# Reordered side-work schedule with row maxima two quads ahead, a new Vector lag rule, and the V bias moved past the softmax

A Trainium2 kernel in raw Bass, reviewed for correctness before it was run.

## The reference

~~~python
import numpy as np
import jax
import jax.numpy as jnp
def _softmax(x, axis=-1):
    return jax.nn.softmax(x, axis=axis)
def _gelu(x):
    return jax.nn.gelu(x, approximate=True)
def _silu(x):
    return jax.nn.silu(x)
def _sigmoid(x):
    return jax.nn.sigmoid(x)
def _layernorm(x, axis=-1, eps=1e-05):
    m = jnp.mean(x, axis=axis, keepdims=True)
    v = jnp.var(x, axis=axis, keepdims=True)
    return (x - m) / jnp.sqrt(v + eps)
def _scatter_add(tgt, idx, src, axis=0):
    return tgt.at[idx].add(src)
def _segment_sum(src, seg, n):
    return jax.ops.segment_sum(src, seg, n)
kernel_name = 'mk_seq_postln_d1_jaxref_r4_4be0c8'
def setup_inputs(seed: int=0):
    np.random.seed(seed)
    _w = jnp.asarray
    def _L0_attn_setup():
        import jax, jax.numpy as jnp
        import numpy as np
        D_MODEL = 256
        NHEAD = 16
        WIN = 128
        key = jax.random.key(seed)
        k0, k1, k2 = jax.random.split(key, 3)
        B, S = (4, 1024)
        x = jax.random.normal(k0, (B, S, D_MODEL), dtype=jnp.float32)
        Wqkv = jax.random.normal(k1, (D_MODEL, 3 * D_MODEL), dtype=jnp.float32) * 0.02
        bqkv = jnp.zeros((3 * D_MODEL,), dtype=jnp.float32)
        Wout = jax.random.normal(k2, (D_MODEL, D_MODEL), dtype=jnp.float32) * 0.02
        bout = jnp.zeros((D_MODEL,), dtype=jnp.float32)
        return {'x': x, 'Wqkv': Wqkv, 'bqkv': bqkv, 'Wout': Wout, 'bout': bout}
    _L0_attn_in = _L0_attn_setup()
    def _L0_ffn_setup():
        import jax, jax.numpy as jnp
        import numpy as np
        EPS = 1e-05
        def _quantize(W):
            gamma = jnp.mean(jnp.abs(W))
            return jnp.clip(jnp.round(W / (gamma + EPS)), -1.0, 1.0)
        key = jax.random.key(seed)
        k_x, k_w1, k_b1, k_w2, k_b2 = jax.random.split(key, 5)
        n_embd = 256
        d_ff = 4 * n_embd
        B, S = (4, 1024)
        bound1 = 1.0 / np.sqrt(n_embd)
        bound2 = 1.0 / np.sqrt(d_ff)
        x = jax.random.normal(k_x, (B, S, n_embd), dtype=jnp.float32)
        W1 = jax.random.uniform(k_w1, (d_ff, n_embd), jnp.float32, -bound1, bound1)
        b1 = jax.random.uniform(k_b1, (d_ff,), jnp.float32, -bound1, bound1)
        W2 = jax.random.uniform(k_w2, (n_embd, d_ff), jnp.float32, -bound2, bound2)
        b2 = jax.random.uniform(k_b2, (n_embd,), jnp.float32, -bound2, bound2)
        return {'x': x, 'W1': W1, 'b1': b1, 'W2': W2, 'b2': b2}
    _L0_ffn_in = _L0_ffn_setup()
    _d = {'L0_attn_x': _L0_attn_in['x'], 'L0_attn_Wqkv': _L0_attn_in['Wqkv'], 'L0_attn_bqkv': _L0_attn_in['bqkv'], 'L0_attn_Wout': _L0_attn_in['Wout'], 'L0_attn_bout': _L0_attn_in['bout'], 'L0_ffn_W1': _L0_ffn_in['W1'], 'L0_ffn_b1': _L0_ffn_in['b1'], 'L0_ffn_W2': _L0_ffn_in['W2'], 'L0_ffn_b2': _L0_ffn_in['b2']}
    _x0 = _d['L0_attn_x']
    _d['L0_attn_x'] = jax.random.normal(jax.random.fold_in(jax.random.key(seed), 1), (16, 512, 256), dtype=_x0.dtype)
    del _x0
    return _d
def reference(L0_attn_x, L0_attn_Wqkv, L0_attn_bqkv, L0_attn_Wout, L0_attn_bout, L0_ffn_W1, L0_ffn_b1, L0_ffn_W2, L0_ffn_b2):
    def _L0_attn_ref(x, Wqkv, bqkv, Wout, bout):
        import jax, jax.numpy as jnp
        import numpy as np
        D_MODEL = 256
        NHEAD = 16
        WIN = 128
        B, S, dm = x.shape
        H, W = (NHEAD, WIN)
        Dh = dm // H
        nb = S // W
        qkv = (x @ Wqkv + bqkv).reshape(B, S, 3, H, Dh)
        q = qkv[:, :, 0].transpose(0, 2, 1, 3)
        k = qkv[:, :, 1].transpose(0, 2, 1, 3)
        v = qkv[:, :, 2].transpose(0, 2, 1, 3)
        qb = q.reshape(B, H, nb, W, Dh)
        kb = k.reshape(B, H, nb, W, Dh)
        vb = v.reshape(B, H, nb, W, Dh)
        kp = jnp.pad(kb, ((0, 0), (0, 0), (1, 1), (0, 0), (0, 0)))
        vp = jnp.pad(vb, ((0, 0), (0, 0), (1, 1), (0, 0), (0, 0)))
        kwin = jnp.concatenate([kp[:, :, :-2], kp[:, :, 1:-1], kp[:, :, 2:]], axis=3)
        vwin = jnp.concatenate([vp[:, :, :-2], vp[:, :, 1:-1], vp[:, :, 2:]], axis=3)
        scale = jnp.float32(1.0 / np.sqrt(dm))
        scores = jnp.einsum('bhnqd,bhnkd->bhnqk', qb, kwin) * scale
        n = jnp.arange(nb)[:, None, None]
        i = jnp.arange(W)[None, :, None]
        j = jnp.arange(3 * W)[None, None, :]
        qpos = n * W + i
        kpos = n * W - W + j
        mask = (jnp.abs(kpos - qpos) <= W) & (kpos >= 0) & (kpos < S)
        scores = jnp.where(mask[None, None], scores, jnp.float32(-1e+30))
        attn = jax.nn.softmax(scores, axis=-1)
        out = jnp.einsum('bhnqk,bhnkd->bhnqd', attn, vwin)
        out = out.reshape(B, H, S, Dh).transpose(0, 2, 1, 3).reshape(B, S, dm)
        return out @ Wout + bout
    def _L0_ffn_ref(x, W1, b1, W2, b2):
        import jax, jax.numpy as jnp
        import numpy as np
        EPS = 1e-05
        def _quantize(W):
            gamma = jnp.mean(jnp.abs(W))
            return jnp.clip(jnp.round(W / (gamma + EPS)), -1.0, 1.0)
        Wq1 = _quantize(W1)
        Wq2 = _quantize(W2)
        h = jax.nn.relu(jnp.einsum('bsd,fd->bsf', x, Wq1) + b1)
        out = jnp.einsum('bsf,df->bsd', h, Wq2) + b2
        return out
    x = L0_attn_x
    x = _layernorm(x + _L0_attn_ref(x, L0_attn_Wqkv, L0_attn_bqkv, L0_attn_Wout, L0_attn_bout), axis=-1)
    x = _layernorm(x + _L0_ffn_ref(x, L0_ffn_W1, L0_ffn_b1, L0_ffn_W2, L0_ffn_b2), axis=-1)
    return x
_drawn_inputs = setup_inputs
def setup_inputs(seed=0):
    import zlib
    import numpy as np
    out = dict(_drawn_inputs(seed))
    spreads = {'L0_attn_bqkv': (0.0, 0.1), 'L0_attn_bout': (0.0, 0.1)}
    factors = {'L0_attn_Wqkv': 8.0, 'L0_ffn_b1': 21.92, 'L0_ffn_b2': 64.0}
    for name, (base, spread) in spreads.items():
        noise = np.random.default_rng([zlib.crc32(name.encode()), seed]).standard_normal(out[name].shape)
        drawn = base * np.exp(spread * noise) if base else spread * noise
        out[name] = jnp.asarray(drawn.astype(out[name].dtype))
    for name, factor in factors.items():
        out[name] = (out[name] * factor).astype(out[name].dtype)
    return out
~~~

## The kernel before

This version passed the check below.

Parts that the change does not touch are left out, as marked.

~~~python
from contextlib import ExitStack
import concourse.bass as bass
from concourse import mybir
F32 = mybir.dt.float32
F32R = mybir.dt.float32r
BF16 = mybir.dt.bfloat16
ALU = mybir.AluOpType
ACT = mybir.ActivationFunctionType
P = 128
B, S, D = 16, 512, 256
H, DH, W = 16, 16, 128
FF = 1024
NB = S // W
KC = D // P
FC = FF // P
QUADS = H // 4
TB = S // P
EPS = 1e-5
SCALE = 1.0 / 16.0
MASKED = -1e30
POOL_CONSTANTS = 9
PCOL = {1: (0, 384, 0, 384), 2: (768, 384, 128, 384), 3: (1536, 512, 256, 256), 0: (1792, 512, 0, 256)}
PW = 2560
SIDE = [
    [("qk", 0), "pva", "pvb", "ut", ("qk", 1), ("ot", 0), ("ot", 1), ("vp", 0), "nmt", ("op", 0), ("op", 1), "ln1"],
    [("vp", 1), "pva", "pvb", "ut", ("qk", 2), "x1", ("x1t", 0), ("x1t", 1), ("qk", 3), "nmt", ("f1", 0, 0),
     ("f1", 0, 1)],
    [("f1", 0, 2), ("f1", 0, 3), "pva", "pvb", "ut", "xs", ("f2", 0), "nmt", ("ln2", 0), ("f1", 1, 0)],
    [("f1", 1, 1), ("f1", 1, 2), "pva", ("out", 0), ("f1", 1, 3), "pvb", "ut", "nmt", ("f2", 1), ("ln2", 1),
     ("out", 1)],
]
COST = {"qk": (3072, 6), "vp": (3072, 12), "op": (3072, 12), "ut": (1024, 4), "ot": (1024, 4), "x1t": (1024, 4),
        "nmt": (800, 4), "f1": (2560, 10), "f2": (8192, 32), "pva": (3200, 2), "pvb": (3200, 2)}
SCORE_UNITS, MAX_UNITS = 12, 16
LAGGING = {"qk", "ot", "x1t", "f1"}
N_SHARED = 3
USES_BANK = {"ut", "qk", "ot", "op", "vp", "x1t", "f1", "f2", "nmt"}
POST = {"ot", "op", "ln1", "x1", "x1t", "f1", "f2", "ln2", "out"}
def name_of(step):
    return step if isinstance(step, str) else step[0]
def banks():
    out, n = {}, 0
    for v in range(QUADS):
        for step in SIDE[v]:
            if name_of(step) in USES_BANK:
                out[(v, step)] = n % N_SHARED
                n += 1
    assert n % N_SHARED == 0
    return out
def weave():
    out = []
    for v in range(QUADS):
        total = sum(COST.get(name_of(s), (0, 0))[0] for s in SIDE[v])
        before_nmt = sum(COST.get(name_of(s), (0, 0))[0] for s in SIDE[v][:SIDE[v].index("nmt")])
        units = [((i + 0.5) / SCORE_UNITS * total, "scores", i) for i in range(SCORE_UNITS)]
        units += [((i + 0.5) / MAX_UNITS * before_nmt * 0.97, "max", i) for i in range(MAX_UNITS)]
        units.sort()
        at, slot = 0, []
        for s in SIDE[v]:
            cost, places = COST.get(name_of(s), (0, 0))
            slot.append([(int((pos - at) / cost * places), kind, i)
                         for pos, kind, i in units if cost and at <= pos < at + cost])
            at += cost
        out.append(slot)
    return out
BANK = banks()
WOVEN = weave()
def stages(at):
    if at is None:
        return True, True, True, True
    return 0 <= at < B, 1 <= at <= B, 0 <= at + 1 < B, 0 <= at + 2 < B
def row_of(v, step, at):
    attn, post, nxt, nxt2 = stages(at)
    name = name_of(step)
    if name in POST:
        return (-1, None) if post else None
    if name in ("qk", "vp"):
        return (1, None) if nxt else None
    if name == "xs":
        return (2, None) if nxt2 else None
    if name == "nmt":
        return max_quad(v, at)
    if v == 0:
        return (-1, 3) if post else None
    return (0, v - 1) if attn else None
def max_quad(v, at):
    attn, _, nxt, _ = stages(at)
    if v < 3:
        return (0, v + 1) if attn else None
    return (1, 0) if nxt else None
def dve_order(v):
    out, late = [], None
    for step, woven in zip(SIDE[v], WOVEN[v]):
        for _, kind, i in woven:
            if kind == "max":
                out.append(("max", i))
                if late is not None:
                    out.append(("side", late))
                    late = None
        if late is not None:
            out.append(("side", late))
            late = None
        if name_of(step) in LAGGING:
            late = step
        else:
            out.append(("side", step))
    return out + ([("side", late)] if late is not None else [])
def steps(eng, step):
    for at in (-2, -1, 0):
        step(at, at)
    with eng.Fori(1, B - 2) as b:
        step(b, None)
    for at in (B - 2, B - 1, B):
        step(at, at)
def in_register(eng, count):
    if isinstance(count, int):
        return count
    reg = eng.alloc_register()
    eng.reg_mov(reg, count)
    return eng.snap(reg)
def postln_layer(nc, xT, x, wqkv, bqk, bv, wout, bout, w1T, b1, w2T, b2, out):
    ctx = ExitStack()
    with ctx:
        def sb(name, shape, dt=F32):
            return ctx.enter_context(nc.sbuf_tensor(name, shape, dt))
        def sem(name):
            return ctx.enter_context(nc.semaphore(name))
        WQKV = [sb("wqkv_hi", [P, KC, 3 * D], F32R), sb("wqkv_lo", [P, KC, 3 * D], F32R)]
        WOUT = [sb("wout_hi", [P, KC, D], F32R), sb("wout_lo", [P, KC, D], F32R)]
        W1Q = sb("w1q", [P, KC, FF], F32R)
        W2Q = sb("w2q", [P, FC, D], F32R)
        B1 = sb("b1_rows", [2, FF], F32R)
        ONES2 = sb("ones_rows", [2, S // 2], F32R)
        BQK = sb("bqk", [P, 4])
        BV = sb("bv_rep", [P, D])
        BOUT = sb("bout_rep", [P, D])
        B2 = sb("b2_rep", [P, D])
        IDN = sb("identity", [P, P])
        ONES = sb("ones", [P, P])
        BAND = sb("band", [P, 3 * W])
        XRAW = sb("x_raw", [P, KC, S])
        XT = [sb("xT_hi", [P, KC, S], F32R), sb("xT_lo", [P, KC, S], F32R)]
        QK = [[sb(f"qk{j}_hi", [P, S], F32R), sb(f"qk{j}_lo", [P, S], F32R)] for j in range(4)]
        SQ = sb("q_stack", [P, 8, S], F32R)
        SK = sb("k_stack", [P, 8, S], F32R)
        VN = sb("v_next", [P, TB, D])
        VAUG = sb("v_aug", [P, QUADS, TB, 4, 32])
        PR = sb("probs", [P, 2, 2, PW])
        U = sb("u", [P, S])
        RC = sb("recip", [P, TB * 4])
        ON = sb("o_norm", [P, TB, D])
        OT = [sb("oT_hi", [P, KC, S], F32R), sb("oT_lo", [P, KC, S], F32R)]
        Y = sb("y", [P, TB, D])
        X1 = sb("x1", [P, TB, D])
        X1T = [sb("x1T_hi", [P, KC, S], F32R), sb("x1T_lo", [P, KC, S], F32R)]
        HID = [sb("hid_hi", [P, FC, S // 2], F32R), sb("hid_lo", [P, FC, S // 2], F32R)]
        B1R = X1[0:1].rearrange("p t d -> p (t d)")
        RMAX = sb("rmax", [P, NB, 4])
        NM = sb("neg_max", [P, NB, 2, 4])
        NMT = sb("neg_maxT", [8, S], F32R)
        ST = sb("ln_stats", [P, TB, 6])
        MV1 = sb("ln1_mv", [P, TB, 2])
        MV2 = sb("ln2_mv", [P, TB, 2])
        VE = sb("var_eps", [P, TB])
        HALF = sb("minus_half", [P, TB])
        RS1 = sb("ln1_rstd", [P, TB])
        RS2 = sb("ln2_rstd", [P, TB])
        ABS = sb("abs_sums", [P, 2])
        THR = sb("thresholds", [P, 4])
        def bank(name):
            return ctx.enter_context(nc.psum_tensor(name, [P, 512], F32))
        PST = [bank("st_a"), bank("st_b")]
        PMX = [bank("mx_a"), bank("mx_b")]
        PUP = bank("pv")
        PG = [bank(f"shared{n}") for n in range(N_SHARED)]
        PRF = [PR[:, i].rearrange("p g w -> p (g w)") for i in range(2)]
        W1RAW = PRF[0][:, 0:KC * FF].rearrange("p (c n) -> p c n", c=KC)
        W2RAW = PRF[0][:, KC * FF:KC * FF + FC * D].rearrange("p (c n) -> p c n", c=FC)
        WQRAW = PRF[1][:, 0:KC * 3 * D].rearrange("p (c n) -> p c n", c=KC)
        WORAW = PRF[1][:, KC * 3 * D:KC * 4 * D].rearrange("p (c n) -> p c n", c=KC)
        QTMP = PRF[1][:, KC * 4 * D:KC * 4 * D + KC * FF].rearrange("p (c n) -> p c n", c=KC)
# ... lines 182 to 217 left out
        s_otf = sem("oT_full")
        s_oth = sem("oT_hi_done")
        s_otl = sem("oT_lo_done")
        s_xr = sem("x_residual_in")
# ... lines 222 to 240 left out
        s_rs2 = sem("ln2_rstd_done")
        s_o = sem("out_done")
        s_od = sem("out_stored")
        block = ctx.enter_context(nc.Block())
        @block.sync
        def _(sp):
            sp.dma_start(WQRAW, wqkv.rearrange("(c p) n -> p c n", p=P)).then_inc(s_wq, 16)
            sp.dma_start(WORAW, wout.rearrange("(c p) n -> p c n", p=P)).then_inc(s_wq, 16)
            sp.dma_start(BQK[:, :], bqk).then_inc(s_small, 16)
            sp.dma_start(BV[:, :], bv[None, :].to_broadcast([P, D])).then_inc(s_small, 16)
            sp.dma_start(BOUT[:, :], bout[None, :].to_broadcast([P, D])).then_inc(s_small, 16)
            sp.dma_start(B2[:, :], b2[None, :].to_broadcast([P, D])).then_inc(s_small, 16)
            sp.dma_start(B1R, b1[None, :]).then_inc(s_small, 16)
            sp.dma_start(W1RAW, w1T.rearrange("(c p) n -> p c n", p=P)).then_inc(s_w12, 16)
            sp.dma_start(W2RAW, w2T.rearrange("(c p) n -> p c n", p=P)).then_inc(s_w12, 16)
            sp.wait_ge(s_wsplit_l, 3)
            sp.dma_start(B1[1:2, :].bitcast(F32), Y[0:1, :, :].rearrange("p t d -> p (t d)")).then_inc(s_small, 16)
            sp.wait_ge(s_small, 96)
            sp.wait_ge(s_const, POOL_CONSTANTS)
            def stack(r, v, first):
                c, ih = v // 2, v % 2
                sp.wait_ge(s_qkh, 4 * r + 2 * c + 2)
                sp.wait_ge(s_qkl, 4 * r + 2 * c + 2)
                if not first:
                    sp.wait_ge(s_stf, 12 * (4 * r - 4 + v) + 12)
                half = slice(64 * ih, 64 * ih + 64)
                heads = slice(4 * ih, 4 * ih + 4)
                for dst, j, terms in ((SQ, 2 * c, (0, 1, 0)), (SK, 2 * c + 1, (0, 0, 1))):
                    for t, part in enumerate(terms):
                        rows = slice(64 * c + 16 * t, 64 * c + 16 * t + 16)
                        sp.dma_start(dst[rows, heads, :].bitcast(F32), QK[j][part][half, :].bitcast(F32)).then_inc(s_stk[v], 16)
            def step(b, at):
                attn, post, nxt, nxt2 = stages(at)
                if nxt2:
                    if at != -2:
                        sp.wait_ge(s_xh, b + 2)
                        sp.wait_ge(s_xl, b + 2)
                    sp.dma_start(XRAW[:, :, :], xT[bass.ds(b + 2, 1)].rearrange("a (c p) t -> p (a c) t", p=P)) \
                        .then_inc(s_x, 16)
                for v in range(QUADS):
                    if v < 2 and attn:
                        stack(b, v + 2, at == 0)
                    if v >= 2 and nxt:
                        stack(b + 1, v - 2, at == -1)
                    if v == 0 and post:
                        if at != 1:
                            sp.wait_ge(s_x1, 4 * (b - 1))
                        sp.dma_start(Y[:, :, :], x[bass.ds(b - 1, 1)].rearrange("a (t p) d -> p (a t) d", p=P)) \
                            .then_inc(s_xr, 16)
                    q = max_quad(v, at)
                    if q is not None:
                        r, vq = b + q[0], q[1]
                        sp.wait_ge(s_nmt, 4 * r + vq + 1)
                        c, ih = vq // 2, vq % 2
                        sp.dma_start(SQ[64 * c + 48:64 * c + 50, 4 * ih:4 * ih + 4, :].bitcast(F32),
                                     NMT[:, :].bitcast(F32)).then_inc(s_nmin[vq], 16)
                if post:
                    store(b, 0)
                    store(b, 1)
            def store(b, hf):
                sp.wait_ge(s_o, 4 * (b - 1) + 2 * hf + 2)
                sp.dma_start(out[bass.ds(b - 1, 1), 256 * hf:256 * hf + 256].rearrange("a (t p) d -> p (a t) d", p=P),
                             X1[:, 2 * hf:2 * hf + 2, :]).then_inc(s_od, 16)
            steps(sp, step)
            sp.wait_ge(s_od, 32 * B)
        @block.tensor
        def _(pe):
# ... lines 308 to 315 left out
            def bank_free(n, b):
                if reader[n] is not None:
                    s, per_row, count, dr = reader[n]
                    pe.wait_ge(s, per_row * (b + dr) + count)
                return PG[n]
            def scores(b, v, i, at):
                g, u = i // 3, i % 3
# ... lines 323 to 334 left out
                    col += n
                mm.then_inc(s_stf, 1)
            def max_scores(r, v, i, first):
                g, n = i // 4, i % 4
                c, hd = v // 2, 4 * (v % 2) + g
                rows = slice(64 * c, 64 * c + 48)
                lo, hi = max(0, n - 1) * W, min(NB, n + 2) * W
                if i == 0:
                    pe.wait_ge(s_stk[v], 96 * r + 96)
                if not (first and i < 2):
                    pe.wait_ge(s_mxr, 16 * (4 * r + v) + i - 1)
                pe.matmul(PMX[i % 2][:, 0:hi - lo], SQ[rows, hd, W * n:W * n + W], SK[rows, hd, lo:hi],
                          start=True, stop=True).then_inc(s_mxf, 1)
            def split3(ps, lhs, rhs, passed):
                terms = [(a, z, kc) for kc in range(KC) for a, z in ((0, 0), (1, 0), (0, 1))]
                for n, (a, z, kc) in enumerate(terms):
                    passed()
                    mm = pe.matmul(ps, lhs(a, kc), rhs(z, kc), start=(n == 0), stop=(n == len(terms) - 1))
                return mm
            def side_work(v, step, b, dr, vq, at, passed):
                name = name_of(step)
                r = b + dr
                first = at is not None and at + dr == 0
                G, n = None, BANK.get((v, step))
                if n is not None:
                    G = bank_free(n, b)
                if name == "pva" or name == "pvb":
                    q = 4 * r + vq
                    if name == "pva":
                        pe.wait_ge(s_mask, 2 * q + 2)
                        pe.wait_ge(s_va, q + 1)
                        if not (first and vq == 0):
                            pe.wait_ge(s_u, q)
                    for m in ((0, 1) if name == "pva" else (2, 3)):
                        passed()
                        col, pitch, q0, n = PCOL[m]
                        for g in range(4):
                            lo = col + pitch * (g % 2)
                            mm = pe.matmul(PUP[32 * g:32 * g + 32, q0:q0 + n], VAUG[:, vq, m, g, :],
                                           PR[:, vq % 2, g // 2, lo:lo + n], start=(m == 0), stop=(m == 3),
                                           skip_group_check=True)
                    if name == "pvb":
                        mm.then_inc(s_pvf, 1)
                elif name == "ut":
                    pe.wait_ge(s_u, 4 * r + vq + 1)
                    for t in range(TB):
# ... lines 381 to 400 left out
                elif name == "vp":
                    i = step[1]
                    for t in (2 * i, 2 * i + 1):
                        mm = split3(G[:, D * (t % 2):D * (t % 2) + D],
                                    lambda a, kc: XT[a][:, kc, P * t:P * t + P],
                                    lambda z, kc: WQKV[z][:, kc, 2 * D:3 * D], passed)
                    mm.then_inc(s_vf, 1)
                    reader[n] = (s_v, 2, i + 1, dr)
                elif name == "ot":
# ... lines 410 to 416 left out
                elif name == "op":
                    i = step[1]
                    pe.wait_ge(s_oth, 2 * r + 2)
                    pe.wait_ge(s_otl, 2 * r + 2)
                    for t in (2 * i, 2 * i + 1):
# ... lines 422 to 434 left out
                elif name == "f1":
# ... lines 436 to 438 left out
                    if first and hf == 0 and p == 0:
                        pe.wait_ge(s_quant, 2)
                        pe.wait_ge(s_small, 96)
                    for k, f in enumerate((2 * p, 2 * p + 1)):
                        ps = G[:, 256 * k:256 * k + 256]
# ... lines 444 to 466 left out
            def step(b, at):
                attn = stages(at)[0]
                for v in range(QUADS):
                    q = max_quad(v, at)
                    for step, woven in zip(SIDE[v], WOVEN[v]):
                        places = [0]
                        def units(until):
                            for place, kind, i in woven:
                                if places[0] <= place < until:
# ... lines 476 to 491 left out
        def _(act):
# ... lines 493 to 497 left out
            act.wait_ge(s_wq, 32)
            act.wait_ge(s_small, 80)
            act.activation(WQKV[0][:, :, :], WQRAW, ACT.Identity).then_inc(s_wsplit_h, 1)
            act.activation(WOUT[0][:, :, :], WORAW, ACT.Identity).then_inc(s_wsplit_h, 1)
            act.activation(B1[0:1, :], B1R, ACT.Identity).then_inc(s_wsplit_h, 1)
            def exp(b, v, i, at):
                q = 4 * b + v
# ... lines 505 to 507 left out
                if at == 0 and v == 0 and i == 0:
                    act.wait_ge(s_quant, 2)
                    act.wait_ge(s_wsplit_l, 3)
                first, n = ((0, 384), (768, 384), (1536, 512))[u]
                lo = first + n * (g % 2)
                act.wait_ge(s_stf, 12 * q + i + 1)
                act.activation(PR[:, v % 2, g // 2, lo:lo + n], PST[i % 2][:, 0:n], ACT.Exp, scale=SCALE) \
                    .then_inc(s_exp, 1)
            def side_work(v, step, b, dr, vq, at):
                name = name_of(step)
                r = b + dr
                first = at is not None and at + dr == 0
                n = BANK.get((v, step))
                G = PG[n] if n is not None else None
                if name == "xs":
                    act.wait_ge(s_x, 16 * r + 16)
                    if not first:
                        act.wait_ge(s_qkf, 4 * r)
                        act.wait_ge(s_vf, 2 * r)
                    act.activation(XT[0][:, :, :], XRAW[:, :, :], ACT.Identity).then_inc(s_xh, 1)
                elif name == "qk":
                    j = step[1]
                    act.wait_ge(s_qkf, 4 * r + j + 1)
                    if not first:
                        act.wait_ge(s_stk[2 * (j // 2)], 96 * r)
                        act.wait_ge(s_stk[2 * (j // 2) + 1], 96 * r)
                    act.activation(QK[j][0][:, :], G[:, :], ACT.Identity, bias=BQK[:, j:j + 1]) \
                        .then_inc(s_qkh, 1)
                elif name == "nmt":
                    q = 4 * r + vq
                    act.wait_ge(s_nmtf, q + 1)
                    if not (first and vq == 0):
                        act.wait_ge(s_nmin[(vq + 3) % 4], 16 * r + (0 if vq == 0 else 16))
                    act.activation(NMT[:, :], G[0:8, :], ACT.Identity).then_inc(s_nmt, 1)
                elif name == "pvb":
                    q = 4 * r + vq
                    act.wait_ge(s_pvf, q + 1)
                    if not (first and vq == 0):
                        act.wait_ge(s_utf, q)
                    act.activation(U[:, :], PUP[:, :], ACT.Identity).then_inc(s_u, 1)
                elif name == "ot":
                    i = step[1]
                    act.wait_ge(s_otf, 2 * r + i + 1)
                    if not first:
                        act.wait_ge(s_opf, 2 * r)
                    act.activation(OT[0][:, i, :], G[:, :], ACT.Identity).then_inc(s_oth, 1)
                elif name == "x1t":
                    i = step[1]
                    act.wait_ge(s_x1tf, 2 * r + i + 1)
                    if not first:
                        act.wait_ge(s_f1f, 8 * r)
                    act.activation(X1T[0][:, i, :], G[:, :], ACT.Identity).then_inc(s_x1h, 1)
                elif name == "f1":
                    hf, p = step[1], step[2]
                    act.wait_ge(s_f1f, 8 * r + 4 * hf + p + 1)
                    if not (first and hf == 0):
                        act.wait_ge(s_f2f, 2 * r + hf)
                    act.activation(HID[0][:, 2 * p:2 * p + 2, :].rearrange("p f t -> p (f t)"), G[:, :],
                                   ACT.Relu).then_inc(s_hh, 1)
            def step(b, at):
                attn = stages(at)[0]
                for v in range(QUADS):
                    for step, woven in zip(SIDE[v], WOVEN[v]):
                        for _, kind, i in woven:
                            if kind == "scores" and attn:
                                exp(b, v, i, at)
                        row = row_of(v, step, at)
                        if row is not None:
                            side_work(v, step, b, *row, at)
            steps(act, step)
        @block.vector
        def _(dve):
            dve.memset(ONES[:, :], 1.0).then_inc(s_dconst, 1)
            dve.wait_ge(s_gam, 1)
            dve.tensor_scalar(THR[:, 0:2], PG[0][:, 0:2], 1.0 / (D * FF), EPS, ALU.mult, ALU.add) \
                .then_inc(s_dconst, 1)
            dve.wait_ge(s_dconst, 2)
# ... lines 585 to 587 left out
            dve.wait_ge(s_wsplit_h, 3)
            dve.tensor_tensor(WQKV[1][:, :, :], WQRAW, WQKV[0][:, :, :].bitcast(F32), ALU.subtract) \
                .then_inc(s_wsplit_l, 1)
            dve.tensor_tensor(WOUT[1][:, :, :], WORAW, WOUT[0][:, :, :].bitcast(F32), ALU.subtract) \
                .then_inc(s_wsplit_l, 1)
            dve.tensor_tensor(Y[0:1, :, :].rearrange("p t d -> p (t d)"), B1R, B1[0:1, :].bitcast(F32),
                              ALU.subtract).then_inc(s_wsplit_l, 1)
            def quantise():
                dve.wait_ge(s_thr, 1)
                for i, (raw, dst) in enumerate(((W1RAW, W1Q), (W2RAW, W2Q))):
# ... lines 598 to 602 left out
                    dve.scalar_tensor_tensor(dst[:, :, :], raw, THR[:, i:i + 1], tmp, ALU.is_gt, ALU.subtract) \
                        .then_inc(s_quant, 1)
            def row_max(r, v, i, first):
                g, n = i // 4, i % 4
                if i == 0 and not (first and v == 0):
                    count = in_register(dve, 4 * r + v)
                    dve.wait_ge(s_const, POOL_CONSTANTS)
                    dve.wait_ge(s_nm, count)
                a, z = (W if n == 0 else 0), (2 * W if n == NB - 1 else 3 * W)
                count = in_register(dve, 16 * (4 * r + v) + i + 1)
                dve.wait_ge(s_const, POOL_CONSTANTS)
                dve.wait_ge(s_mxf, count)
                ps = PMX[i % 2][:, 0:z - a]
                dve.tensor_tensor_reduce(ps, ps, BAND[:, a:z], 1.0, -3e38, ALU.add, ALU.max,
                                         RMAX[:, n, g:g + 1]).then_inc(s_mxr, 1)
            def neg_max(r, v, first):
                q = 4 * r + v
                dve.wait_ge(s_mxr, 16 * q + 16)
                if not (first and v == 0):
                    dve.wait_ge(s_nmtf, q)
                dve.tensor_scalar(NM[:, :, 0, :].bitcast(F32R), RMAX[:, :, :], -1.0, None, ALU.mult) \
                    .then_inc(s_nmh, 1)
                dve.wait_ge(s_nmh, q + 1)
                dve.scalar_tensor_tensor(NM[:, :, 1, :], RMAX[:, :, :], -1.0, NM[:, :, 0, :], ALU.mult,
                                         ALU.subtract).then_inc(s_nm, 1)
            def side_work(v, step, b, dr, vq, at):
                name = name_of(step)
                r = b + dr
                first = at is not None and at + dr == 0
                n = BANK.get((v, step))
                G = PG[n] if n is not None else None
                if name == "qk":
                    j = step[1]
                    dve.wait_ge(s_qkh, 4 * r + j + 1)
                    dve.scalar_tensor_tensor(QK[j][1][:, :], G[:, :], BQK[:, j:j + 1],
                                             QK[j][0][:, :].bitcast(F32), ALU.add, ALU.subtract) \
                        .then_inc(s_qkl, 1)
                elif name == "vp":
                    i = step[1]
                    dve.wait_ge(s_vf, 2 * r + i + 1)
                    if i == 0 and not first:
                        dve.wait_ge(s_va, 4 * r)
                    dve.tensor_tensor(VN[:, 2 * i:2 * i + 2, :], G[:, :].rearrange("p (t d) -> p t d", t=2),
                                      BV[:, None, :].to_broadcast([P, 2, D]), ALU.add).then_inc(s_v, 1)
                elif name == "ut":
                    q = 4 * r + vq
                    dve.wait_ge(s_utf, q + 1)
                    if not (first and vq == 0):
                        dve.wait_ge(s_on, q)
                    sums = G[:, :].rearrange("p (a e) -> p a e", e=32)
                    dve.reciprocal(RC[:, :], sums[:, :, 16]).then_inc(s_rc, 1)
                    dve.wait_ge(s_rc, q + 1)
                    if vq == 0 and not first:
                        dve.wait_ge(s_otf, 2 * r)
                    dve.tensor_tensor(ON[:, :, 64 * vq:64 * vq + 64].rearrange("p t (g d) -> p t g d", g=4),
                                      sums[:, :, 0:16].rearrange("p (t g) d -> p t g d", t=TB),
                                      RC[:, :].rearrange("p (t g) -> p t g", t=TB)[:, :, :, None]
                                      .to_broadcast([P, TB, 4, DH]), ALU.mult).then_inc(s_on, 1)
                elif name == "ot":
                    i = step[1]
                    dve.wait_ge(s_oth, 2 * r + i + 1)
                    dve.tensor_tensor(OT[1][:, i, :], G[:, :], OT[0][:, i, :].bitcast(F32), ALU.subtract) \
                        .then_inc(s_otl, 1)
                elif name == "op":
                    i = step[1]
                    dve.wait_ge(s_opf, 2 * r + i + 1)
                    dve.wait_ge(s_xrb, r + 1)
                    y = Y[:, 2 * i:2 * i + 2, :]
                    dve.tensor_tensor(y, G[:, :].rearrange("p (t d) -> p t d", t=2), y, ALU.add) \
                        .then_inc(s_y, 1)
                elif name == "ln1":
                    if not first:
                        dve.wait_ge(s_mv2, 4 * r)
                        dve.wait_ge(s_x1, 4 * r)
# ... lines 677 to 679 left out
                    for t in range(TB):
# ... lines 681 to 683 left out
                        dve.bn_aggr(MV1[:, t, :], ST[:, t, :]).then_inc(s_mv1, 1)
                elif name == "x1":
                    dve.wait_ge(s_rs1, r + 1)
                    if not first:
                        dve.wait_ge(s_od, 32 * r)
                    for t in range(TB):
                        dve.tensor_scalar(X1[:, t, :], Y[:, t, :], MV1[:, t, 0:1], RS1[:, t:t + 1],
                                          ALU.subtract, ALU.mult).then_inc(s_x1, 1)
                elif name == "x1t":
                    i = step[1]
                    dve.wait_ge(s_x1h, 2 * r + i + 1)
                    dve.tensor_tensor(X1T[1][:, i, :], G[:, :], X1T[0][:, i, :].bitcast(F32), ALU.subtract) \
                        .then_inc(s_x1l, 1)
                elif name == "f1":
                    hf, p = step[1], step[2]
                    dve.wait_ge(s_hh, 8 * r + 4 * hf + p + 1)
                    pair = [h[:, 2 * p:2 * p + 2, :].rearrange("p f t -> p (f t)") for h in HID]
                    dve.scalar_tensor_tensor(pair[1], G[:, :], 0.0, pair[0].bitcast(F32), ALU.max,
                                             ALU.subtract).then_inc(s_hl, 1)
                elif name == "f2":
                    hf = step[1]
# ... lines 705 to 722 left out
                elif name == "out":
                    hf = step[1]
                    dve.wait_ge(s_rs2, 2 * r + hf + 1)
                    for t in (2 * hf, 2 * hf + 1):
                        dve.tensor_scalar(X1[:, t, :], X1[:, t, :], MV2[:, t, 0:1], RS2[:, t:t + 1],
                                          ALU.subtract, ALU.mult).then_inc(s_o, 1)
            def step(b, at):
                if at == 0:
# ... lines 731 to 745 left out
        def _(pool):
# ... lines 747 to 761 left out
            def mask(b, v, g):
# ... lines 763 to 774 left out
                last.then_inc(s_mask, 1)
            def v_in_place(r, v, first):
                count = in_register(pool, 4 * (r - 1) + v + 1)
                made = in_register(pool, 2 * r + 2)
                pool.wait_ge(s_const, POOL_CONSTANTS)
                pool.wait_ge(s_v, made)
                if not first:
                    pool.wait_ge(s_pvf, count)
                pool.tensor_copy(VAUG[:, v, :, :, 0:DH],
                                 VN[:, :, 64 * v:64 * v + 64].rearrange("p t (g d) -> p t g d", g=4)) \
                    .then_inc(s_va, 1)
            def side_work(v, step, b, dr, vq, at):
                name = name_of(step)
                r = b + dr
                if name == "xs":
                    pool.wait_ge(s_xh, r + 1)
                    pool.tensor_tensor(XT[1][:, :, :], XRAW[:, :, :], XT[0][:, :, :].bitcast(F32),
                                       ALU.subtract).then_inc(s_xl, 1)
                elif name == "ot" and step[1] == 0:
                    pool.wait_ge(s_xr, 16 * r + 16)
                    pool.tensor_tensor(Y[:, :, :], Y[:, :, :], BOUT[:, None, :].to_broadcast([P, TB, D]),
                                       ALU.add).then_inc(s_xrb, 1)
                elif name == "ln1":
                    count = in_register(pool, 4 * r + 4)
                    pool.wait_ge(s_const, POOL_CONSTANTS)
                    pool.wait_ge(s_mv1, count)
                    pool.tensor_scalar(VE[:, :], MV1[:, :, 1], 1.0, EPS, ALU.mult, ALU.add).then_inc(s_ve, 1)
                    pool.wait_ge(s_ve, 3 * r + 1)
                    pool.tensor_tensor(RS1[:, :], VE[:, :], HALF[:, :], ALU.pow).then_inc(s_rs1, 1)
                elif name == "x1t" and step[1] == 1:
                    pool.wait_ge(s_x1tf, 2 * r + 2)
                    pool.tensor_tensor(X1[:, :, :], X1[:, :, :], B2[:, None, :].to_broadcast([P, TB, D]),
                                       ALU.add).then_inc(s_x1b, 1)
                elif name == "ln2":
                    hf = step[1]
# ... lines 810 to 812 left out
                    pool.wait_ge(s_mv2, count)
                    pool.tensor_scalar(VE[:, two], MV2[:, two, 1], 1.0, EPS, ALU.mult, ALU.add).then_inc(s_ve, 1)
                    pool.wait_ge(s_ve, 3 * r + 2 + hf)
                    pool.tensor_tensor(RS2[:, two], VE[:, two], HALF[:, two], ALU.pow).then_inc(s_rs2, 1)
            def step(b, at):
                attn = stages(at)[0]
                for v in range(QUADS):
                    if v == 0 and attn:
                        for vq in range(3):
                            v_in_place(b, vq, at == 0)
                    for step, woven in zip(SIDE[v], WOVEN[v]):
                        if attn:
                            for _, kind, i in woven:
                                if kind == "scores" and i in (5, 11):
                                    mask(b, v, i // 3)
                            if v == 0 and step == "ut":
                                v_in_place(b, 3, at == 0)
                        row = row_of(v, step, at)
                        if row is not None:
                            side_work(v, step, b, *row, at)
            steps(pool, step)
def kernel(L0_attn_x, L0_attn_Wqkv, L0_attn_bqkv, L0_attn_Wout, L0_attn_bout, L0_ffn_W1, L0_ffn_b1,
           L0_ffn_W2, L0_ffn_b2):
    import numpy as np
    from concourse import bacc
    from concourse.bass_utils import run_bass_kernel_spmd
    x = np.ascontiguousarray(L0_attn_x)
    wqkv = np.asarray(L0_attn_Wqkv)
    bqkv = np.asarray(L0_attn_bqkv)
    order = np.arange(2 * D).reshape(2, 2, 2, 4, DH).transpose(1, 0, 2, 4, 3).reshape(-1)
    arrays = {
        "x": x,
        "xT": np.ascontiguousarray(x.transpose(0, 2, 1)),
        "wqkv": np.ascontiguousarray(np.concatenate([wqkv[:, order], wqkv[:, 2 * D:]], axis=1)),
        "bqk": np.ascontiguousarray(bqkv[order].reshape(4, P).T),
        "bv": np.ascontiguousarray(bqkv[2 * D:]),
        "wout": np.ascontiguousarray(L0_attn_Wout),
        "bout": np.ascontiguousarray(L0_attn_bout),
        "w1T": np.ascontiguousarray(np.asarray(L0_ffn_W1).T),
        "b1": np.ascontiguousarray(L0_ffn_b1),
        "w2T": np.ascontiguousarray(np.asarray(L0_ffn_W2).T),
        "b2": np.ascontiguousarray(L0_ffn_b2),
    }
    nc = bacc.Bacc("TRN2", target_bir_lowering=False, num_devices=1)
    aps = {n: nc.dram_tensor(f"in_{n}", a.shape, mybir.dt.from_np(a.dtype), kind="ExternalInput").ap()
           for n, a in arrays.items()}
    out = nc.dram_tensor("out", (B, S, D), F32, kind="ExternalOutput").ap()
    postln_layer(nc, out=out, **aps)
    result = run_bass_kernel_spmd(nc, [{f"in_{n}": a for n, a in arrays.items()}], core_ids=[0])
    return result.results[0]["out"]
~~~

## The change

The change spreads the row-max units evenly over each quad slot by computing maxima two quads ahead, so a quad's maxima finish a slot before its `nmt` transposes. `SIDE` is reordered, and `dve_order` becomes a FIFO in which PSUM readers trail by one max unit, to keep the Vector engine off the critical path. The V evacuation moves to ScalarE. The V bias is added per partition while evacuating the transposed attention output, which is equivalent because the softmax weights sum to one.

~~~diff
--- before.py
+++ after.py
@@ -21,19 +21,19 @@
 POOL_CONSTANTS = 9
 PCOL = {1: (0, 384, 0, 384), 2: (768, 384, 128, 384), 3: (1536, 512, 256, 256), 0: (1792, 512, 0, 256)}
 PW = 2560
 SIDE = [
-    [("qk", 0), "pva", "pvb", "ut", ("qk", 1), ("ot", 0), ("ot", 1), ("vp", 0), "nmt", ("op", 0), ("op", 1), "ln1"],
-    [("vp", 1), "pva", "pvb", "ut", ("qk", 2), "x1", ("x1t", 0), ("x1t", 1), ("qk", 3), "nmt", ("f1", 0, 0),
-     ("f1", 0, 1)],
-    [("f1", 0, 2), ("f1", 0, 3), "pva", "pvb", "ut", "xs", ("f2", 0), "nmt", ("ln2", 0), ("f1", 1, 0)],
-    [("f1", 1, 1), ("f1", 1, 2), "pva", ("out", 0), ("f1", 1, 3), "pvb", "ut", "nmt", ("f2", 1), ("ln2", 1),
-     ("out", 1)],
+    [("qk", 0), "pva", "nmt", "pvb", ("qk", 1), "ut", ("vp", 0), ("ot", 0), ("ot", 1), ("vp", 1), ("op", 0), ("op", 1),
+     "ln1"],
+    [("qk", 2), "pva", "nmt", "pvb", ("qk", 3), "ut", "x1", ("x1t", 0), ("x1t", 1), ("f1", 0, 0), ("f1", 0, 1),
+     ("f1", 0, 2)],
+    [("f1", 0, 3), "xs", "pva", "nmt", "pvb", ("f1", 1, 0), "ut", ("f2", 0), ("ln2", 0), ("f1", 1, 1)],
+    [("f1", 1, 2), "pva", "nmt", ("f1", 1, 3), ("out", 0), "pvb", ("f2", 1), ("ln2", 1), "ut", ("out", 1)],
 ]
 COST = {"qk": (3072, 6), "vp": (3072, 12), "op": (3072, 12), "ut": (1024, 4), "ot": (1024, 4), "x1t": (1024, 4),
         "nmt": (800, 4), "f1": (2560, 10), "f2": (8192, 32), "pva": (3200, 2), "pvb": (3200, 2)}
 SCORE_UNITS, MAX_UNITS = 12, 16
-LAGGING = {"qk", "ot", "x1t", "f1"}
+LAG = {"qk": 1, "ot": 1, "x1t": 1, "f1": 1, "op": 1, "ut": 1, "f2": 1}
 N_SHARED = 3
 USES_BANK = {"ut", "qk", "ot", "op", "vp", "x1t", "f1", "f2", "nmt"}
 POST = {"ot", "op", "ln1", "x1", "x1t", "f1", "f2", "ln2", "out"}
 def name_of(step):
@@ -50,11 +50,10 @@
 def weave():
     out = []
     for v in range(QUADS):
         total = sum(COST.get(name_of(s), (0, 0))[0] for s in SIDE[v])
-        before_nmt = sum(COST.get(name_of(s), (0, 0))[0] for s in SIDE[v][:SIDE[v].index("nmt")])
         units = [((i + 0.5) / SCORE_UNITS * total, "scores", i) for i in range(SCORE_UNITS)]
-        units += [((i + 0.5) / MAX_UNITS * before_nmt * 0.97, "max", i) for i in range(MAX_UNITS)]
+        units += [((i + 0.3) / MAX_UNITS * total, "max", i) for i in range(MAX_UNITS)]
         units.sort()
         at, slot = 0, []
         for s in SIDE[v]:
             cost, places = COST.get(name_of(s), (0, 0))
@@ -78,34 +77,34 @@
         return (1, None) if nxt else None
     if name == "xs":
         return (2, None) if nxt2 else None
     if name == "nmt":
-        return max_quad(v, at)
+        if v < 3:
+            return (0, v + 1) if attn else None
+        return (1, 0) if nxt else None
     if v == 0:
         return (-1, 3) if post else None
     return (0, v - 1) if attn else None
 def max_quad(v, at):
     attn, _, nxt, _ = stages(at)
-    if v < 3:
-        return (0, v + 1) if attn else None
-    return (1, 0) if nxt else None
+    if v < 2:
+        return (0, v + 2) if attn else None
+    return (1, v - 2) if nxt else None
 def dve_order(v):
-    out, late = [], None
+    out, late, maxima = [], [], 0
+    def due(now):
+        while late and late[0][0] <= now:
+            out.append(("side", late.pop(0)[1]))
     for step, woven in zip(SIDE[v], WOVEN[v]):
         for _, kind, i in woven:
             if kind == "max":
                 out.append(("max", i))
-                if late is not None:
-                    out.append(("side", late))
-                    late = None
-        if late is not None:
-            out.append(("side", late))
-            late = None
-        if name_of(step) in LAGGING:
-            late = step
-        else:
-            out.append(("side", step))
-    return out + ([("side", late)] if late is not None else [])
+                maxima += 1
+                due(maxima)
+        late.append((maxima + LAG.get(name_of(step), 0), step))
+        due(maxima)
+    due(MAX_UNITS + 100)
+    return out
 def steps(eng, step):
     for at in (-2, -1, 0):
         step(at, at)
     with eng.Fori(1, B - 2) as b:
@@ -131,9 +130,9 @@
         W2Q = sb("w2q", [P, FC, D], F32R)
         B1 = sb("b1_rows", [2, FF], F32R)
         ONES2 = sb("ones_rows", [2, S // 2], F32R)
         BQK = sb("bqk", [P, 4])
-        BV = sb("bv_rep", [P, D])
+        BV = sb("bv_cols", [P, KC])
         BOUT = sb("bout_rep", [P, D])
         B2 = sb("b2_rep", [P, D])
         IDN = sb("identity", [P, P])
         ONES = sb("ones", [P, P])
@@ -246,9 +245,9 @@
         def _(sp):
             sp.dma_start(WQRAW, wqkv.rearrange("(c p) n -> p c n", p=P)).then_inc(s_wq, 16)
             sp.dma_start(WORAW, wout.rearrange("(c p) n -> p c n", p=P)).then_inc(s_wq, 16)
             sp.dma_start(BQK[:, :], bqk).then_inc(s_small, 16)
-            sp.dma_start(BV[:, :], bv[None, :].to_broadcast([P, D])).then_inc(s_small, 16)
+            sp.dma_start(BV[:, :], bv).then_inc(s_small, 16)
             sp.dma_start(BOUT[:, :], bout[None, :].to_broadcast([P, D])).then_inc(s_small, 16)
             sp.dma_start(B2[:, :], b2[None, :].to_broadcast([P, D])).then_inc(s_small, 16)
             sp.dma_start(B1R, b1[None, :]).then_inc(s_small, 16)
             sp.dma_start(W1RAW, w1T.rearrange("(c p) n -> p c n", p=P)).then_inc(s_w12, 16)
@@ -277,18 +276,18 @@
                         sp.wait_ge(s_xl, b + 2)
                     sp.dma_start(XRAW[:, :, :], xT[bass.ds(b + 2, 1)].rearrange("a (c p) t -> p (a c) t", p=P)) \
                         .then_inc(s_x, 16)
                 for v in range(QUADS):
-                    if v < 2 and attn:
-                        stack(b, v + 2, at == 0)
-                    if v >= 2 and nxt:
-                        stack(b + 1, v - 2, at == -1)
+                    if v == 0 and attn:
+                        stack(b, 3, at == 0)
+                    if v > 0 and nxt:
+                        stack(b + 1, v - 1, at == -1)
                     if v == 0 and post:
                         if at != 1:
                             sp.wait_ge(s_x1, 4 * (b - 1))
                         sp.dma_start(Y[:, :, :], x[bass.ds(b - 1, 1)].rearrange("a (t p) d -> p (a t) d", p=P)) \
                             .then_inc(s_xr, 16)
-                    q = max_quad(v, at)
+                    q = row_of(v, "nmt", at)
                     if q is not None:
                         r, vq = b + q[0], q[1]
                         sp.wait_ge(s_nmt, 4 * r + vq + 1)
                         c, ih = vq // 2, vq % 2
@@ -340,9 +339,9 @@
                 rows = slice(64 * c, 64 * c + 48)
                 lo, hi = max(0, n - 1) * W, min(NB, n + 2) * W
                 if i == 0:
                     pe.wait_ge(s_stk[v], 96 * r + 96)
-                if not (first and i < 2):
+                if not (first and v == 0 and i < 2):
                     pe.wait_ge(s_mxr, 16 * (4 * r + v) + i - 1)
                 pe.matmul(PMX[i % 2][:, 0:hi - lo], SQ[rows, hd, W * n:W * n + W], SK[rows, hd, lo:hi],
                           start=True, stop=True).then_inc(s_mxf, 1)
             def split3(ps, lhs, rhs, passed):
@@ -532,8 +531,15 @@
                         act.wait_ge(s_stk[2 * (j // 2)], 96 * r)
                         act.wait_ge(s_stk[2 * (j // 2) + 1], 96 * r)
                     act.activation(QK[j][0][:, :], G[:, :], ACT.Identity, bias=BQK[:, j:j + 1]) \
                         .then_inc(s_qkh, 1)
+                elif name == "vp":
+                    i = step[1]
+                    act.wait_ge(s_vf, 2 * r + i + 1)
+                    if i == 0 and not first:
+                        act.wait_ge(s_va, 4 * r)
+                    act.activation(VN[:, 2 * i:2 * i + 2, :].rearrange("p t d -> p (t d)"), G[:, :],
+                                   ACT.Identity).then_inc(s_v, 1)
                 elif name == "nmt":
                     q = 4 * r + vq
                     act.wait_ge(s_nmtf, q + 1)
                     if not (first and vq == 0):
@@ -549,9 +555,9 @@
                     i = step[1]
                     act.wait_ge(s_otf, 2 * r + i + 1)
                     if not first:
                         act.wait_ge(s_opf, 2 * r)
-                    act.activation(OT[0][:, i, :], G[:, :], ACT.Identity).then_inc(s_oth, 1)
+                    act.activation(OT[0][:, i, :], G[:, :], ACT.Identity, bias=BV[:, i:i + 1]).then_inc(s_oth, 1)
                 elif name == "x1t":
                     i = step[1]
                     act.wait_ge(s_x1tf, 2 * r + i + 1)
                     if not first:
@@ -636,15 +642,8 @@
                     dve.wait_ge(s_qkh, 4 * r + j + 1)
                     dve.scalar_tensor_tensor(QK[j][1][:, :], G[:, :], BQK[:, j:j + 1],
                                              QK[j][0][:, :].bitcast(F32), ALU.add, ALU.subtract) \
                         .then_inc(s_qkl, 1)
-                elif name == "vp":
-                    i = step[1]
-                    dve.wait_ge(s_vf, 2 * r + i + 1)
-                    if i == 0 and not first:
-                        dve.wait_ge(s_va, 4 * r)
-                    dve.tensor_tensor(VN[:, 2 * i:2 * i + 2, :], G[:, :].rearrange("p (t d) -> p t d", t=2),
-                                      BV[:, None, :].to_broadcast([P, 2, D]), ALU.add).then_inc(s_v, 1)
                 elif name == "ut":
                     q = 4 * r + vq
                     dve.wait_ge(s_utf, q + 1)
                     if not (first and vq == 0):
@@ -660,9 +659,10 @@
                                       .to_broadcast([P, TB, 4, DH]), ALU.mult).then_inc(s_on, 1)
                 elif name == "ot":
                     i = step[1]
                     dve.wait_ge(s_oth, 2 * r + i + 1)
-                    dve.tensor_tensor(OT[1][:, i, :], G[:, :], OT[0][:, i, :].bitcast(F32), ALU.subtract) \
+                    dve.scalar_tensor_tensor(OT[1][:, i, :], G[:, :], BV[:, i:i + 1], OT[0][:, i, :].bitcast(F32),
+                                             ALU.add, ALU.subtract) \
                         .then_inc(s_otl, 1)
                 elif name == "op":
                     i = step[1]
                     dve.wait_ge(s_opf, 2 * r + i + 1)
@@ -844,9 +844,9 @@
         "x": x,
         "xT": np.ascontiguousarray(x.transpose(0, 2, 1)),
         "wqkv": np.ascontiguousarray(np.concatenate([wqkv[:, order], wqkv[:, 2 * D:]], axis=1)),
         "bqk": np.ascontiguousarray(bqkv[order].reshape(4, P).T),
-        "bv": np.ascontiguousarray(bqkv[2 * D:]),
+        "bv": np.ascontiguousarray(bqkv[2 * D:].reshape(KC, P).T),
         "wout": np.ascontiguousarray(L0_attn_Wout),
         "bout": np.ascontiguousarray(L0_attn_bout),
         "w1T": np.ascontiguousarray(np.asarray(L0_ffn_W1).T),
         "b1": np.ascontiguousarray(L0_ffn_b1),
~~~

## The check

The check is the build for the chip, then a run in the instruction-level simulator with its race detector on. The run must end, and the outputs must be finite and agree with the reference within bounds. The ways it can end:

A. it passes
B. a data race: two accesses to the same memory (SBUF, PSUM or DRAM) that nothing orders, a PSUM bank conflict among them
C. a semaphore race: a wait that different increments can meet, or an increment or clear that is not ordered with a wait and can change what the wait sees
D. deadlock or hang: instructions wait on each other for ever, whether the build finds the cycle, the simulator stops, or the run times out
E. NaN or inf turns up in an output or on the way
F. wrong values: finite, but they differ from the reference by more than the check allows
G. a read of memory that was never written or still holds another tile's data, or an access out of bounds
H. the build refuses the kernel: no space, an operand or instruction that the hardware rules do not allow, or a check of the builder such as low-precision accumulation
I. the chip stops the program with an error

## The review, before the run

The main risk is cyclic waiting. Tensor, Vector and Scalar each run a fixed order generated from `SIDE`, and both `SIDE` and the Vector order changed.

**Slot 1, Tensor against Vector.**
- `SIDE[1]` costs total 24096, so max unit i sits at 1506·(i+0.3).
- `ut` covers [13344, 14368), `("x1t",0)` covers [14368, 15392) and `("x1t",1)` covers [15392, 16416).
- Unit 9 (14005.8) falls in `ut`. Unit 10 (15511.8) falls in `("x1t",1)`. The Tensor engine therefore issues unit 10 only after all of `("x1t",0)`.
- In `dve_order`, `maxima` is 10 when `ut` arrives. With `LAG` 1, `ut` is queued as (11, ut).
- `x1` is queued as (10, x1), but `while late and late[0][0] <= now` looks only at the head, so `x1` waits behind `ut`.
- The emitted Vector order is max 9, qk3, max 10, ut, x1, x1t0.
- `row_max` 10 waits `s_mxf` for Tensor unit 10. That unit is behind `("x1t",0)`, which transposes X1 and so must wait for `s_x1` from Vector's `x1`. `x1` is behind `row_max` 10.
- This is a closed cycle. The Tensor-side `x1t` wait is in omitted code, but the transpose cannot be correct without it.
- At at = -1 and 0 there is no post stage, so the cycle first closes in the loop at b = 1. The old `dve_order` flushed the late step before a following non-lagging one, so `x1` was not held.

**Slot 2, Scalar against Tensor.**
- `("f1",1,0)` now precedes `("f2",0)`. HID holds one half, and ScalarE's f1 does `act.wait_ge(s_f2f, 2 * r + hf)`, so f1(1,0) waits for f2(0).
- Score spacing is 2008. s5 falls in f1(1,0), s6 in `ut`, and s7 to s10 inside `f2`, which covers [13344, 21536).
- `PST[i % 2]` has two buffers, so s8 needs exp 6. ScalarE issues exp 6 only after the blocked f1(1,0).
- f2(0) cannot finish with s8 woven inside it. This is a second, independent cycle.

**Checked and sound:**
- Stacks: `stack(b, 3)` in slot 0 and `stack(b + 1, v - 1)` afterwards each precede their max slot. Each waits for the previous row's scores through `s_stf`, and qk0/1 (slot 0) and qk2/3 (slot 1) come early enough.
- QK reuse: `s_stk[...] >= 96*r` on both quads still covers the stack DMAs.
- The `nmt` quad is (b, v+1), and its maxima are made in slot v-1. SP now uses `row_of(v, "nmt", at)`, which matches.
- The omitted Vector step must call `neg_max` after unit 15. Calling it at `nmt` would be another deadlock, because `row_max` 0 waits on `s_nm`.
- PMX: the wait is now skipped only for `first and v == 0 and i < 2`. Otherwise 16·(4r+v)+i-1 is exactly the reader of unit i-2.
- Shared banks: 10+9+6+5 = 30 uses, divisible by 3. Across the step boundary, f2(1) already waits for all f1 readers, and slot 0's early max units order f2(1)'s reader before `nmt`.
- VN: ScalarE writes after `s_va >= 4*r`. Pool's `v_in_place(b, 3)` sits at slot 0 `ut`, ahead of vp0, and needs only pvb and exp 5. `s_v` still gets two increments per row.
- Slot 0: ot0 needs `ut`, emitted after max 8 (in vp0). op0 needs ot1, emitted after max 11 (in vp1). Both units precede their consumer on Tensor.
- Slot 3: f2(1) needs f1(1,3), released by max 7 in `pvb`, which is earlier on Tensor.
- BV: `bqkv[2*D:].reshape(KC, P).T` gives feature 128·i+p, matching `OT[:, i]`. `s_small >= 80` covers its load, and Vector inherits that through `s_oth`.
- Numerics: normalised weights sum to one, so adding bv after the softmax is exact up to rounding. The hi/lo pair adds the bias in both halves.

The least trusted place is the `ut`, `x1`, `("x1t",0)` run of slot 1 under the FIFO in `dve_order`.

A 2%, B 2%, C 1%, D 92%, E 0.5%, F 1%, G 0.5%, H 0.5%, I 0.5%.

Forecast: D

## The result

The version deadlocked.

~~~text
DeadlockException: Deadlock detected!
simulate(): machine quiescent with 13 timeline(s) still parked — deadlock:
  core 0 I-1298: parked on DeviceAcquire { device: Engine { engine: PE, component: WAIT_STAGE }, role: OTHER, parts: DeviceParts { mask: 65535, mode: 0 } }
  core 0 I-1298: parked on SemWait { wait: SyncWait { sync_type: semaphore, id: 153, ant_name: Some("x1_done"), wait_mode: sem_ge_reg, wait_value: None, wait_reg: Some("PE_tmp_937") }, receive_overhead_ns: 29 }
  core 0 I-1299: parked on DeviceAcquire { device: Engine { engine: PE, component: WAIT_STAGE }, role: OTHER, parts: DeviceParts { mask: 65535, mode: 0 } }
  core 0 I-1301: parked on DeviceAcquire { device: Engine { engine: PE, component: WAIT_STAGE }, role: OTHER, parts: DeviceParts { mask: 65535, mode: 0 } }
  core 0 I-222: parked on SemWait { wait: SyncWait { sync_type: semaphore, id: 134, ant_name: Some("scores_full"), wait_mode: sem_ge_reg, wait_value: None, wait_reg: Some("SP_tmp_219") }, receive_overhead_ns: 0 }
  core 0 I-3660: parked on SemWait { wait: SyncWait { sync_type: semaphore, id: 134, ant_name: Some("scores_full"), wait_mode: sem_ge_reg, wait_value: None, wait_reg: Some("Activation_tmp_3657") }, receive_overhead_ns: 8 }
  core 0 I-3663: parked on DeviceAcquire { device: Engine { engine: Activation, component: WAIT_STAGE }, role: OTHER, parts: DeviceParts { mask: 65535, mode: 0 } }
  core 0 I-4979: parked on SemWait { wait: SyncWait { sync_type: semaphore, id: 124, ant_name: Some("max_scores_full"), wait_mode: sem_ge_reg, wait_value: None, wait_reg: Some("DVE_DVE_reg_4971_snap_4975") }, receive_overhead_ns: 7 }
  core 0 I-4981: parked on DeviceAcquire { device: Engine { engine: DVE, component: WAIT_STAGE }, role: OTHER, parts: DeviceParts { mask: 65535, mode: 0 } }
  core 0 I-6353: parked on SemWait { wait: SyncWait { sync_type: semaphore, id: 154, ant_name: Some("x1T_full"), wait_mode: sem_ge_reg, wait_value: None, wait_reg: Some("Pool_tmp_6350") }, receive_overhead_ns: 35 }
  core 0 I-6797: parked on DeviceAcquire { device: Engine { engine: Pool, component: WAIT_STAGE }, role: OTHER, parts: DeviceParts { mask: 65535, mode: 0 } }
  core 0 I-6928: parked on DeviceAcquire { device: Engine { engine: DVE, component: WAIT_STAGE }, role: OTHER, parts: DeviceParts { mask: 65535, mode: 0 } }
  Core 0: PE waits for DVE, DVE waits for PE.
  The program has branches, so an instruction said to be still to come may never run.
[cut]
~~~

## The repair

A later version passed the same check. Against the failing version:

~~~diff
--- before.py
+++ after.py
@@ -18,21 +18,21 @@
 EPS = 1e-5
 SCALE = 1.0 / 16.0
 MASKED = -1e30
 POOL_CONSTANTS = 9
 PCOL = {1: (0, 384, 0, 384), 2: (768, 384, 128, 384), 3: (1536, 512, 256, 256), 0: (1792, 512, 0, 256)}
 PW = 2560
 SIDE = [
     [("qk", 0), "pva", "nmt", "pvb", ("qk", 1), "ut", ("vp", 0), ("ot", 0), ("ot", 1), ("vp", 1), ("op", 0), ("op", 1),
      "ln1"],
-    [("qk", 2), "pva", "nmt", "pvb", ("qk", 3), "ut", "x1", ("x1t", 0), ("x1t", 1), ("f1", 0, 0), ("f1", 0, 1),
+    [("qk", 2), "pva", "x1", "nmt", "pvb", ("x1t", 0), ("x1t", 1), "ut", ("qk", 3), ("f1", 0, 0), ("f1", 0, 1),
      ("f1", 0, 2)],
-    [("f1", 0, 3), "xs", "pva", "nmt", "pvb", ("f1", 1, 0), "ut", ("f2", 0), ("ln2", 0), ("f1", 1, 1)],
+    [("f1", 0, 3), "xs", "pva", "nmt", "pvb", ("f2", 0), "ut", ("f1", 1, 0), ("ln2", 0), ("f1", 1, 1)],
     [("f1", 1, 2), "pva", "nmt", ("f1", 1, 3), ("out", 0), "pvb", ("f2", 1), ("ln2", 1), "ut", ("out", 1)],
 ]
 COST = {"qk": (3072, 6), "vp": (3072, 12), "op": (3072, 12), "ut": (1024, 4), "ot": (1024, 4), "x1t": (1024, 4),
         "nmt": (800, 4), "f1": (2560, 10), "f2": (8192, 32), "pva": (3200, 2), "pvb": (3200, 2)}
 SCORE_UNITS, MAX_UNITS = 12, 16
 LAG = {"qk": 1, "ot": 1, "x1t": 1, "f1": 1, "op": 1, "ut": 1, "f2": 1}
 N_SHARED = 3
 USES_BANK = {"ut", "qk", "ot", "op", "vp", "x1t", "f1", "f2", "nmt"}
 POST = {"ot", "op", "ln1", "x1", "x1t", "f1", "f2", "ln2", "out"}
~~~

## Why

**The fault.** In slot 1 the Vector engine holds `x1` behind a row-max whose scores the Tensor engine issues only after it has received `x1`'s result. Three pieces combine:

- `LAG` now gives `ut` a lag of one max unit.
- `while late and late[0][0] <= now:` releases only from the head of the list, so a step with no lag waits behind a lagged one.
- `SIDE[1]` runs `"ut", "x1", ("x1t", 0), ("x1t", 1)`, and `weave()` puts no max unit between `ut` and the end of `("x1t", 0)`.

**The arithmetic.** The slot's costs sum to 24096, so max unit i stands at 1506·(i+0.3).

- `ut` covers [14368−1024, 14368) and holds unit 9 (14005.8).
- `("x1t", 0)` covers [14368, 15392) and holds no unit.
- `("x1t", 1)` covers [15392, 16416) and holds unit 10 (15511.8).

In `dve_order`, ten maxima have been emitted when `ut` arrives, so it is queued at 11. `x1` is queued at 10, but the head is `ut` at 11, so neither leaves. Unit 10 raises the count to 11 and both go out after it.

**Code order.**

- Vector: max 9, qk3, max 10, `ut`, `x1`.
- Tensor: `ut` with unit 9, `("x1t", 0)`, then `("x1t", 1)` with unit 10.

Tensor at `("x1t", 0)` needs Vector's `x1`, which stands after `row_max` 10 on Vector. Vector at `row_max` 10 needs `s_mxf` from unit 10, which stands after `("x1t", 0)` on Tensor. Each waits for something behind the other's wait.

`post` is false for at = −2, −1 and 0. The first `x1t` therefore comes at b = 1, the loop's first trip, and that trip cannot get past it.

**The message.** PE is parked on `x1_done`, DVE on `max_scores_full`, and the tool says "PE waits for DVE, DVE waits for PE". The other waits are consequences. Activation and SP wait on `scores_full`, which Tensor no longer advances. Pool waits on `x1T_full`, which the blocked transposes would raise.

**The repair.** The line that removes this cycle is the new `SIDE[1]`, where `x1` follows `pva`.

- Unit 2 has released `qk2` by then, and `pva` leaves at once, so the list is empty and `x1` is emitted straight after max 3.
- Tensor issues units 0 to 3 within `qk2` and `pva`, well before `("x1t", 0)`, which now starts at 10272. Neither wait of this cycle points backwards now.

This cures the order rather than hiding it. The head-of-list rule in `dve_order` is unchanged, so another `SIDE` order could bring the fault back.

The `SIDE[2]` edit, which puts `("f2", 0)` before `("f1", 1, 0)`, has no part in the reported cycle. It matches a second cycle inferred from the printed lines (the score wait and the place where `s_f2f` is raised are left out):

- ScalarE's f1(1,0) waits `s_f2f`.
- exp 6 stands behind that wait on ScalarE.
- Score 8, woven inside f2(0), needs the buffer that exp 6 frees.

The run stopped one slot earlier and never reached it, so that cycle is not run.

The V bias move, the ScalarE evacuation of V, the `max_scores` guard and the stack schedule are untouched by the repair and play no part.

**Not settled.** Tensor's `x1t` code is left out, and the message names its semaphore but not the value. The register-held wait values are not printed, so unit 10 rests on the count above. No run separates the two `SIDE` edits, nor shows whether moving `("qk", 3)` was needed.

## On a chip

It would hang on a chip as well. The Trainium skill's "TensorE: Matmul & The Clock Gate" says VectorE's queue is strict FIFO and matmuls stay in program order, and its "Debugging Trainium Hangs" lists an unsatisfiable set of semaphore waits as a cause of hangs. No chip run is shown.

## The review in hindsight

The forecast was right, and so was the cause. The deciding step was to write out the emitted order, "max 9, qk3, max 10, ut, x1, x1t0", and set it beside the place of unit 10 on Tensor, inside `("x1t",1)`. The tool's pair, PE on `x1_done` and DVE on `max_scores_full`, matches the cycle described. The review also said openly that Tensor's `x1t` wait was inferred, and the message bears the inference out.

The second cycle, in slot 2, follows from the printed ScalarE order and the two score buffers, and the repair reorders that very place. It still depends on where `s_f2f` is raised, in lines left out, and the run ended before the first slot 2 that runs `f2`. It was stated as fact, and no run shown confirms it.

## What to carry to other kernels

When a generated schedule delays some steps, write out each engine's final order and check every wait against it, not only the table the order comes from. A first-in-first-out list with per-step delays also delays a step whose own delay is zero, whenever a step that is not yet due stands ahead of it. The producer of a step must leave that list before any wait on work the consumer engine issues after that step. Count this with the real unit positions, because a unit falling on the other side of a step boundary can close such a cycle.
